# Rescheduling of the reciprocal-square-root refinement and its hi/lo split among the vector engine's tiles in the convolution and layer-norm phase

A Trainium2 kernel in raw Bass, reviewed for correctness before it was run.

## The reference

~~~python
import numpy as np
import jax
import jax.numpy as jnp
def _softmax(x, axis=-1):
    return jax.nn.softmax(x, axis=axis)
def _gelu(x):
    return jax.nn.gelu(x, approximate=True)
def _silu(x):
    return jax.nn.silu(x)
def _sigmoid(x):
    return jax.nn.sigmoid(x)
def _layernorm(x, axis=-1, eps=1e-5):
    m = jnp.mean(x, axis=axis, keepdims=True)
    v = jnp.var(x, axis=axis, keepdims=True)
    return (x - m) / jnp.sqrt(v + eps)
def _scatter_add(tgt, idx, src, axis=0):
    return tgt.at[idx].add(src)
def _segment_sum(src, seg, n):
    return jax.ops.segment_sum(src, seg, n)
kernel_name = 'mk_conv_seq_d1_conv_nchw64_c0af1e'
def setup_inputs(seed: int = 0):
    np.random.seed(seed)
    _w = jnp.asarray
    def _rec_inputs():
        import jax
        import jax.numpy as jnp
        _gk = jax.random.key(seed)
        x = -0.000125 + 0.9999 * jax.random.normal(jax.random.fold_in(_gk, 1), (2, 64, 512, 512), jnp.float32)
        return x
    x = _rec_inputs()
    def _L0_conv_setup():
        import jax, jax.numpy as jnp
        import numpy as np
        from jax import lax
        _REC_LO = np.array([0.23037781330885523, 0.7148465705525415, 0.6308807679295904, -0.02798376941698385, -0.18703481171888114, 0.030841381835986965, 0.032883011666982945, -0.010597401784997278], dtype=np.float32)
        _DEC_LO = _REC_LO[::-1].copy()
        _DEC_HI = (_REC_LO * np.array([-1.0, 1.0] * 4, dtype=np.float32)).copy()
        _FLEN = 8
        _K = 0.1
        _LN_EPS = 1e-05
        def _dwt_last(x):
            pad = [(0, 0)] * (x.ndim - 1) + [(_FLEN - 1, _FLEN - 1)]
            xe = jnp.pad(x, pad, mode='symmetric')[..., 1:]
            L = xe.shape[-1]
            lhs = xe.reshape(-1, 1, L)
            rhs = jnp.stack([jnp.asarray(_DEC_LO[::-1]), jnp.asarray(_DEC_HI[::-1])])[:, None, :]
            y = lax.conv_general_dilated(lhs, rhs, window_strides=(2,), padding='VALID')
            y = y.reshape(x.shape[:-1] + (2, y.shape[-1]))
            return (y[..., 0, :], y[..., 1, :])
        def _dwt_axis(x, axis):
            x = jnp.swapaxes(x, axis, -1)
            a, d = _dwt_last(x)
            return (jnp.swapaxes(a, axis, -1), jnp.swapaxes(d, axis, -1))
        key = jax.random.key(seed)
        k1, k2, k3 = jax.random.split(key, 3)
        B, C, H, W = (2, 64, 512, 512)
        x = jax.random.normal(k1, (B, C, H, W), dtype=jnp.float32)
        conv_w = jax.random.normal(k2, (C, C), dtype=jnp.float32) * (1.0 / np.sqrt(C))
        conv_b = jax.random.normal(k3, (C,), dtype=jnp.float32) * 0.01
        ln_w = jnp.ones((C,), dtype=jnp.float32)
        ln_b = jnp.zeros((C,), dtype=jnp.float32)
        return {'x': x, 'conv_w': conv_w, 'conv_b': conv_b, 'ln_w': ln_w, 'ln_b': ln_b}
    _L0_conv_all = _L0_conv_setup()
    _L0_conv_in = {k: v for k, v in _L0_conv_all.items() if k in ('conv_w', 'conv_b', 'ln_w', 'ln_b', )}
    del _L0_conv_all
    return {
        "x": x,
        "L0_conv_conv_w": _L0_conv_in["conv_w"],
        "L0_conv_conv_b": _L0_conv_in["conv_b"],
        "L0_conv_ln_w": _L0_conv_in["ln_w"],
        "L0_conv_ln_b": _L0_conv_in["ln_b"],
    }
def reference(x, L0_conv_conv_w, L0_conv_conv_b, L0_conv_ln_w, L0_conv_ln_b):
    import jax
    import jax.numpy as jnp
    def _L0_conv_ref(x, conv_w, conv_b, ln_w, ln_b):
        import jax, jax.numpy as jnp
        import numpy as np
        from jax import lax
        _REC_LO = np.array([0.23037781330885523, 0.7148465705525415, 0.6308807679295904, -0.02798376941698385, -0.18703481171888114, 0.030841381835986965, 0.032883011666982945, -0.010597401784997278], dtype=np.float32)
        _DEC_LO = _REC_LO[::-1].copy()
        _DEC_HI = (_REC_LO * np.array([-1.0, 1.0] * 4, dtype=np.float32)).copy()
        _FLEN = 8
        _K = 0.1
        _LN_EPS = 1e-05
        def _dwt_last(x):
            pad = [(0, 0)] * (x.ndim - 1) + [(_FLEN - 1, _FLEN - 1)]
            xe = jnp.pad(x, pad, mode='symmetric')[..., 1:]
            L = xe.shape[-1]
            lhs = xe.reshape(-1, 1, L)
            rhs = jnp.stack([jnp.asarray(_DEC_LO[::-1]), jnp.asarray(_DEC_HI[::-1])])[:, None, :]
            y = lax.conv_general_dilated(lhs, rhs, window_strides=(2,), padding='VALID')
            y = y.reshape(x.shape[:-1] + (2, y.shape[-1]))
            return (y[..., 0, :], y[..., 1, :])
        def _dwt_axis(x, axis):
            x = jnp.swapaxes(x, axis, -1)
            a, d = _dwt_last(x)
            return (jnp.swapaxes(a, axis, -1), jnp.swapaxes(d, axis, -1))
        B, C, H, W = x.shape
        aW, dW = _dwt_last(x)
        _, u_LH = _dwt_axis(aW, -2)
        u_HL, _ = _dwt_axis(dW, -2)
        gm = jnp.sqrt(u_LH ** 2 + u_HL ** 2 + 1e-08)
        g = 1.0 / (1.0 + gm ** 2 / _K ** 2)
        up = lambda t: jax.image.resize(t, (B, C, H, W), method='linear')
        u_k = x + up(g * u_LH) + up(g * u_HL)
        y = jnp.einsum('bchw,oc->bohw', u_k, conv_w) + conv_b[None, :, None, None]
        t = jnp.moveaxis(y, 1, -1)
        mu = jnp.mean(t, axis=-1, keepdims=True)
        var = jnp.mean((t - mu) ** 2, axis=-1, keepdims=True)
        t = (t - mu) / jnp.sqrt(var + _LN_EPS) * ln_w + ln_b
        return jnp.moveaxis(jax.nn.relu(t), -1, 1)
    def _gn(v, G=32, eps=1e-5):
        B_, C_, H_, W_ = v.shape
        g = v.reshape(B_, G, C_ // G, H_, W_)
        m = jnp.mean(g, axis=(2, 3, 4), keepdims=True)
        s = jnp.var(g, axis=(2, 3, 4), keepdims=True)
        return ((g - m) / jnp.sqrt(s + eps)).reshape(v.shape)
    def _ln_c(v, eps=1e-6):
        m = jnp.mean(v, axis=1, keepdims=True)
        s = jnp.var(v, axis=1, keepdims=True)
        return (v - m) / jnp.sqrt(s + eps)
    def _ln_t(v, eps=1e-5):
        m = jnp.mean(v, axis=-1, keepdims=True)
        s = jnp.var(v, axis=-1, keepdims=True)
        return (v - m) / jnp.sqrt(s + eps)
    def _to_tokens(v):
        B_, C_, H_, W_ = v.shape
        return v.reshape(B_, C_, H_ * W_).transpose(0, 2, 1)
    def _from_tokens(t, like):
        B_, C_, H_, W_ = like.shape
        return t.transpose(0, 2, 1).reshape(B_, C_, H_, W_)
    x = _L0_conv_ref(x, L0_conv_conv_w, L0_conv_conv_b, L0_conv_ln_w, L0_conv_ln_b)
    return x
_drawn_inputs = setup_inputs
def setup_inputs(seed=0):
    import zlib
    import numpy as np
    out = dict(_drawn_inputs(seed))
    spreads = {'L0_conv_ln_w': (1.0, 0.2), 'L0_conv_ln_b': (0.0, 0.1)}
    factors = {'L0_conv_conv_b': 5.937}
    for name, (base, spread) in spreads.items():
        noise = np.random.default_rng([zlib.crc32(name.encode()), seed]).standard_normal(out[name].shape)
        drawn = base * np.exp(spread * noise) if base else spread * noise
        out[name] = jnp.asarray(drawn.astype(out[name].dtype))
    for name, factor in factors.items():
        out[name] = (out[name] * factor).astype(out[name].dtype)
    return out
~~~

## The kernel before

This version passed the check below.

~~~python
from contextlib import ExitStack
import concourse.bass as bass
from concourse import mybir
import numpy as np
F32 = mybir.dt.float32
F32R = mybir.dt.float32r
ALU = mybir.AluOpType
ACT = mybir.ActivationFunctionType
AX = mybir.AxisListType
B, C, H, W = 2, 64, 512, 512
P = 128
NIMG = B * C
TAPS = 8
L = (H + TAPS - 1) // 2
NB = H // P
BW = P // 2 + 3
HALF = P + 3
LAP = 2 * HALF - L
K_GATE = 0.1
LN_EPS = 1e-5
GATE_ONE = 1.0 + 1e-8 / K_GATE ** 2
MB = 88
MSTART = [0, MB, 2 * HALF - MB]
MPAD = L + 2
SEG = [(0, 172), (172, 170), (342, 170)]
SEGLOW = [0, 86, L - MB]
PAIRS = L + 1
RG = 4
TPS = B * RG
STEPS = PAIRS // RG
TRIPS = STEPS // 2
WCOLS = 2 * RG
VB = 4
LOW = P // VB // 2
M_LAG = 3
Z_LAG = 5
LAG = 2 * TPS - 1
def filter_bands():
    lo = np.array([0.23037781330885523, 0.7148465705525415, 0.6308807679295904, -0.02798376941698385,
                   -0.18703481171888114, 0.030841381835986965, 0.032883011666982945,
                   -0.010597401784997278], dtype=np.float32)
    hi = (lo * np.array([-1.0, 1.0] * 4, dtype=np.float32))[::-1]
    full = np.zeros((2, L, H), np.float32)
    for f, taps in enumerate((lo, hi)):
        for n in range(L):
            for k in range(TAPS):
                i = 2 * n - (TAPS - 2) + k
                i = -1 - i if i < 0 else 2 * H - 1 - i if i >= H else i
                full[f, n, i] += taps[k]
    bands = np.zeros((P, NB, 2, BW), np.float32)
    for q in range(NB):
        bands[:, q] = full[:, q * BW - 3 * q:q * BW - 3 * q + BW, q * P:(q + 1) * P].transpose(2, 0, 1)
    return bands
def lerp(n):
    s = (n + 0.5) * L / H - 0.5
    i = int(np.floor(s))
    f = s - i
    return i, (0.0 if i < 0 else 1.0 if i + 1 >= L else 1.0 - f), (1.0 if i < 0 else 0.0 if i + 1 >= L else f)
def column_upsampler():
    up = np.zeros((MB, W), np.float32)
    for (w0, n), low in zip(SEG, SEGLOW):
        for w in range(w0, w0 + n):
            i, a, b = lerp(w)
            for k, v in ((i, a), (i + 1, b)):
                if v:
                    up[k - low, w] = v
    return up
def first_row(pair):
    return (8097 * pair - 2000) // 4096
def row_weights():
    f = np.zeros((2, C, PAIRS, 2), np.float32)
    seen = np.zeros(H, int)
    for pair in range(PAIRS):
        for g in range(2):
            h = tile_row(pair) + g
            i, a, b = lerp(h)
            if i + 1 == pair:
                seen[h] += 1
                f[0, :, pair, g], f[1, :, pair, g] = -a, -b
    assert (seen == 1).all()
    return f.reshape(P, 2 * PAIRS)
def tile_row(pair):
    return 0 if pair == 0 else H - 2 if pair == PAIRS - 1 else first_row(pair)
def selectors():
    p = np.arange(P)
    mean = np.zeros((P, TPS // VB, P // VB), np.float32)
    spread = np.zeros((P, TPS, P), np.float32)
    for v in range(TPS // VB):
        for at in (0, LOW):
            mean[p, v, at + 2 * v + p // C] = 1.0 / C
    for t in range(TPS):
        for at in (0, LOW):
            spread[at + P // VB * (t % VB) + 2 * (t // VB) + p // C, t, p] = 1.0
    minus_low = -(p % (P // VB) >= LOW).astype(np.float32)[:, None]
    return mean, spread, minus_low
def build(nc, x, conv_wt, conv_b, ln_w, ln_b, c_bands, c_up, c_rows, c_mean, c_spread, c_low, out):
    m_dram = nc.dram_tensor("m_scratch", (NIMG, MPAD, L), F32, kind="Internal").ap()
    x_img = x.rearrange("b c (q p) w -> (b c) p q w", p=P)
    x_rows_of = x.rearrange("b c h w -> b h c w")
    out_rows_of = out.rearrange("b c h w -> b h c w")
    with ExitStack() as ctx:
        def sb(name, shape, dt=F32):
            return ctx.enter_context(nc.sbuf_tensor(name, shape, dt))
        def sem(name):
            return ctx.enter_context(nc.semaphore(name))
        bands = sb("bands", [P, NB, 2, BW])
        up_in = sb("up_in", [MB, W])
        up_w = sb("up_w", [MB, W], F32R)
        rows_f = sb("rows_f", [P, 2 * PAIRS])
        mean_sel = sb("mean_sel", [P, TPS // VB, P // VB])
        spread_sel = sb("spread_sel", [P, TPS, P], F32R)
        minus_low = sb("minus_low", [P, 1])
        gate_one = sb("gate_one", [P, 1])
        ln_eps = sb("ln_eps", [P, 1])
        zero_row = sb("zero_row", [P, L])
        w_t = sb("w_t", [P, C])
        w_sum = sb("w_sum", [P, 1])
        w_cent = sb("w_cent", [P, C])
        w_blk = sb("w_blk", [P, 2, C])
        b_rows = sb("b_rows", [P, C])
        b_sum = sb("b_sum", [P, 1])
        b_col = sb("b_col", [P, 1])
        b_cent = sb("b_cent", [P, 1])
        lnw_col = sb("lnw_col", [P, 1])
        lnb_col = sb("lnb_col", [P, 1])
        rec = sb("rec", [MB, 2, 3, L])
        resid = sb("resid", [MB, 3, L])
        scaled = sb("scaled", [MB, 3, L])
        x_rows = sb("x_rows", [P, 2, B, RG, W])
        m_out = sb("m_out", [MB, 2, 3, L])
        m_rows = sb("m_rows", [P, 2, B, RG, L])
        w_rows = sb("w_rows", [P, 2, WCOLS, C])
        q_hi = sb("q_hi", [MB, 2, 3, P], F32R)
        q_lo = sb("q_lo", [MB, 2, 3, P], F32R)
        y_sq = sb("y_sq", [P, 2 * VB, W])
        y = sb("y", [P, 2, TPS, W])
        z = sb("z", [P, 2, TPS, W])
        def part(tensor, rows, at, shape):
            dims = [chr(ord("a") + i) for i in range(len(tensor.shape) - 1)]
            flat = tensor[:].rearrange(f"p {' '.join(dims)} -> p ({' '.join(dims)})")
            n = int(np.prod(shape))
            to = [chr(ord("a") + i) for i in range(len(shape))]
            ap = flat[0:rows, at:at + n].rearrange(f"p ({' '.join(to)}) -> p {' '.join(to)}",
                                                   **dict(zip(to[:-1], shape[:-1])))
            return ap, at + n
        x_in, _ = part(y, P, 0, (2, NB, W))
        hfilt, _ = part(x_rows, P, 2 * TPS * W - 2 * NB * 2 * 2 * HALF, (2, NB, 2, 2 * HALF))
        spread_in, _ = part(x_rows, P, 0, (TPS, P))
        sq, _ = part(y_sq, MB, 0, (3, 2, L))
        uv, at = part(z, MB, 0, (2, 3, 2, L))
        det, at = part(z, MB, at, (2, 3, L))
        energy, at = part(z, MB, at, (3, L))
        logd, _ = part(z, MB, at, (3, L))
        var = sb("var", [P, W])
        lvar = sb("lvar", [P, W])
        r_try = sb("r_try", [P, W])
        vr = sb("vr", [P, W])
        vrr = sb("vrr", [P, W])
        rstd = sb("rstd", [P, W])
        r_hi = sb("r_hi", [P, W], F32R)
        r_parts = sb("r_parts", [P, 2, W], F32R)
        banks = ctx.enter_context(nc.psum_tensor("banks", [P, 8, 512], F32))
        bands_in = sem("bands_in")
        const_in = sem("const_in")
        cleared = sem("cleared")
        pads_out = sem("pads_out")
        dve_chain = sem("dve_chain")
        ready = sem("ready")
        x_landed = [sem(f"x_landed{i}") for i in range(2)]
        m_stored = [sem(f"m_stored{i}") for i in range(2)]
        h_done = sem("h_done")
        h_act = sem("h_act")
        h_dve = sem("h_dve")
        folded = sem("folded")
        w_done = sem("w_done")
        uv_done = sem("uv_done")
        sq_done = sem("sq_done")
        det_done = sem("det_done")
        energy_done = sem("energy_done")
        log_done = sem("log_done")
        rec_done = sem("rec_done")
        resid_done = sem("resid_done")
        scaled_done = sem("scaled_done")
        m_done = sem("m_done")
        xr_landed = [[sem(f"xr_landed{i}{b}") for b in range(B)] for i in range(2)]
        mr_landed = [[sem(f"mr_landed{i}{b}") for b in range(B)] for i in range(2)]
        z_stored = [sem(f"z_stored{b}") for b in range(B)]
        wr_done = sem("wr_done")
        q_done = sem("q_done")
        qhi_done = sem("qhi_done")
        q_copied = sem("q_copied")
        y_done = sem("y_done")
        ysq_done = sem("ysq_done")
        y_copied = sem("y_copied")
        v_done = sem("v_done")
        var_done = sem("var_done")
        lvar_done = sem("lvar_done")
        rtry_done = sem("rtry_done")
        vr_done = sem("vr_done")
        vrr_done = sem("vrr_done")
        rstd_done = sem("rstd_done")
        rhi_done = sem("rhi_done")
        r_done = sem("r_done")
        bc_done = sem("bc_done")
        norm_done = sem("norm_done")
        relu_done = [sem(f"relu_done{b}") for b in range(B)]
        NCONST = 10
        WREADY = 1
        block = ctx.enter_context(nc.Block())
        def h_bank(col_block):
            pair = banks[:, 2 * (col_block % 2):2 * (col_block % 2) + 2, 0:2 * HALF]
            return pair.rearrange("p h (f n) -> p h f n", f=2)
        def w_bank(row_block):
            return banks[0:MB, 4 + 2 * (row_block % 2):6 + 2 * (row_block % 2), 0:L]
        def q_bank(t):
            return banks[0:MB, t % 2, 0:3 * P].rearrange("p (s m) -> p s m", s=3)
        def y_bank(t):
            return banks[:, 2 + t % 2, :]
        def v_bank(step):
            return banks[:, 4 + step % 2, :]
        def z_tile(k):
            return z[:, k // TPS % 2, k % TPS, :]
        def bc_bank(t):
            return banks[:, 6 + t % 2, :]
        @block.sync
        def _(sp):
            def load_image(i, u):
                sp.dma_start(x_in[:, u], x_img[i]).then_inc(x_landed[u], 16)
            sp.dma_start(bands[:], c_bands).then_inc(bands_in, 16)
            load_image(0, 0)
            for dst, src in ((up_in[:], c_up), (rows_f[:], c_rows),
                             (mean_sel[:], c_mean), (spread_in, c_spread), (minus_low[:], c_low)):
                sp.dma_start(dst, src).then_inc(const_in, 16)
            sp.dma_start(w_t[:], bass.AP(conv_wt.tensor, 0, [[0, 2], [C, C], [1, C]])).then_inc(const_in, 16)
            for col, src in ((b_col, conv_b), (lnw_col, ln_w), (lnb_col, ln_b)):
                sp.dma_start(col[:], bass.AP(src.tensor, 0, [[0, 2], [1, C], [1, 1]])).then_inc(const_in, 16)
            sp.dma_start(b_rows[:], bass.AP(conv_b.tensor, 0, [[0, P], [1, C]])).then_inc(const_in, 16)
            sp.wait_ge(cleared, 1)
            sp.dma_start(m_dram[:, 0, :], zero_row[:]).then_inc(pads_out, 16)
            sp.dma_start(m_dram[:, MPAD - 1, :], zero_row[:]).then_inc(pads_out, 16)
            load_image(1, 1)
            def store_m(i2, u):
                sp.wait_ge(m_done, 2 * i2 + u + 1)
                for k, at, rows, n in ((0, 0, MB, 0), (1, 0, P - MB, MB),
                                       (1, HALF - MB, L - MB - P, P), (2, 0, MB, L - MB)):
                    sp.dma_start(m_dram[2 * i2 + u, 1 + n:1 + n + rows, :],
                                 m_out[at:at + rows, u, k, :]).then_inc(m_stored[u], 16)
            def images(p, store=True):
                for u in range(2):
                    sp.wait_ge(h_done, 8 * p + NB * u - NB)
                    load_image(2 * p + u, u)
                    if store:
                        store_m(p - M_LAG, u)
            for p in range(1, M_LAG):
                images(p, store=False)
            with sp.Fori(M_LAG, NIMG // 2) as p:
                images(p)
            def load_x(step, u, t):
                b, r = t // RG, t % RG
                pair = RG * step + r
                low = tile_row(pair) if isinstance(step, int) else first_row(pair)
                if not (isinstance(step, int) and step < 2):
                    sp.wait_ge(y_done, TPS * step - 2 * TPS + t + 1)
                sp.dma_start(x_rows[:, u, b, r, :], x_rows_of[b, bass.ds(low, 2)]).then_inc(xr_landed[u][b], 16)
            def load_m(step, u, b):
                if not (isinstance(step, int) and step < 2):
                    sp.wait_ge(q_done, TPS * step - 2 * TPS + RG * b + RG)
                for s in range(2):
                    src = m_dram[b * C:(b + 1) * C, bass.ds(RG * step + s, RG), :]
                    sp.dma_start(m_rows[s * C:(s + 1) * C, u, b], src).then_inc(mr_landed[u][b], 16)
            def store_z(step, u, j):
                b, r = j % B, j // B
                t = RG * b + r
                sp.wait_ge(relu_done[b], 16 * RG * step + 16 * (r + 1))
                sp.wait_ge(z_stored[b], 16 * RG * step + 16 * (r + 1))
                low, rows = first_row(RG * step + r), slice(0, P)
                if isinstance(step, int):
                    low = tile_row(RG * step + r)
                    if RG * step + r == PAIRS - 1:
                        low, rows = H - 1, slice(C, P)
                n = (rows.stop - rows.start) // C
                sp.dma_start(out_rows_of[b, bass.ds(low, n)], z[rows, u, t, :]).then_inc(z_stored[b], 16)
            for t in range(RG):
                load_x(0, 0, t)
            sp.wait_ge(pads_out, 32)
            for u in range(2):
                sp.wait_ge(m_stored[u], 4 * 16 * (C // 2))
            for u in range(2):
                load_m(u, u, 0)
            for i2 in range(NIMG // 2 - M_LAG, NIMG // 2 - 1):
                for u in range(2):
                    store_m(i2, u)
            sp.wait_ge(w_done, 3 * (NIMG - 1))
            for t in range(RG, TPS):
                load_x(0, 0, t)
            sp.wait_ge(w_done, 3 * NIMG)
            for t in range(TPS):
                load_x(1, 1, t)
            for u in range(2):
                store_m(NIMG // 2 - 1, u)
            for u in range(2):
                sp.wait_ge(m_stored[u], 4 * 16 * (NIMG // 2))
            for u in range(2):
                load_m(u, u, 1)
            def step(n, u, store=True):
                for t in range(TPS):
                    if store:
                        store_z(n - Z_LAG, (u - Z_LAG) % 2, t)
                    if t % RG == 0:
                        load_m(n, u, t // RG)
                    load_x(n, u, t)
            for n in range(2, 6):
                step(n, n % 2, store=(n >= Z_LAG))
            with sp.Fori(3, TRIPS) as p:
                for u in range(2):
                    step(2 * p + u, u)
            step(STEPS - 1, 0)
            for n in range(STEPS - Z_LAG, STEPS):
                for j in range(TPS):
                    store_z(n, n % 2, j)
            for b in range(B):
                sp.wait_ge(z_stored[b], 16 * PAIRS + 16)
        @block.tensor
        def _(pe):
            def h_filters(i2, u, first=False):
                pe.wait_ge(x_landed[u], 16 * i2 + 16)
                for q in range(NB):
                    if not (first and q < 2):
                        done = 8 * i2 + NB * u + q - 1
                        pe.wait_ge(h_act, done)
                        pe.wait_ge(h_dve, done)
                    o = h_bank(q)
                    for k in range(NB):
                        n = 64 * (k % 2)
                        last = nc.tensor.matmul(o[:, k // 2, :, n:n + BW], x_in[:, u, k, q * P:(q + 1) * P],
                                                bands[:, k], start=(k % 2 == 0), stop=(k % 2 == 1),
                                                skip_group_check=True)
                    last.then_inc(h_done, 1)
            def w_filters(i2, u, first=False):
                pe.wait_ge(folded, 2 * i2 + u + 1)
                for k in range(3):
                    if not (first and k < 2):
                        done = 6 * i2 + 3 * u + k - 1
                        pe.wait_ge(uv_done, done)
                    o = w_bank(3 * u + k)
                    for f in range(2):
                        for q in range(NB):
                            last = nc.tensor.matmul(o[:, f, 64 * q:64 * q + BW],
                                                    hfilt[:, u, q, 1 - f, MSTART[k]:MSTART[k] + MB],
                                                    bands[:, q, f, :], start=(q == 0), stop=(q == NB - 1),
                                                    skip_group_check=True)
                    last.then_inc(w_done, 1)
            pe.wait_ge(bands_in, 16)
            h_filters(0, 0, first=True)
            h_filters(0, 1)
            w_filters(0, 0, first=True)
            h_filters(1, 0)
            w_filters(0, 1)
            with pe.Fori(1, NIMG // 2 - 1) as p:
                h_filters(p, 1)
                w_filters(p, 0)
                h_filters(p + 1, 0)
                w_filters(p, 1)
            h_filters(NIMG // 2 - 1, 1)
            w_filters(NIMG // 2 - 1, 0)
            w_filters(NIMG // 2 - 1, 1)
            def conv_m(p, k):
                p, k = p + k // (2 * TPS), k % (2 * TPS)
                u, b, r = k // TPS, k % TPS // RG, k % RG
                if r == 0:
                    pe.wait_ge(mr_landed[u][b], 2 * 16 * p + 2 * 16)
                if k % TPS == 0:
                    pe.wait_ge(wr_done, 2 * p + u + 1)
                if not (isinstance(p, int) and p == 0 and k < 2):
                    pe.wait_ge(q_copied, 2 * TPS * p + k - 1)
                for s in range(3):
                    last = nc.tensor.matmul(q_bank(k)[:, s, :], m_rows[:, u, b, r, SEGLOW[s]:SEGLOW[s] + MB],
                                            w_rows[:, u, 2 * r:2 * r + 2, :].rearrange("p g c -> p (g c)"),
                                            start=True, stop=True)
                last.then_inc(q_done, 1)
            def conv(p, k):
                u, b, r = k // TPS, k % TPS // RG, k % RG
                if r == 0:
                    pe.wait_ge(xr_landed[u][b], 16 * RG * p + 16 * RG)
                if not (isinstance(p, int) and p == 0 and k < 2):
                    pe.wait_ge(y_copied, 2 * TPS * p + k - 1)
                o = y_bank(k)
                nc.tensor.matmul(o, w_blk[:].rearrange("p g c -> p (g c)"), x_rows[:, u, b, r, :],
                                 start=True, stop=False, skip_group_check=True)
                pe.wait_ge(q_copied, 2 * TPS * p + k + 1)
                for s, (w0, n) in enumerate(SEG):
                    for part in (q_hi, q_lo):
                        last = nc.tensor.matmul(o[:, w0:w0 + n], part[:, k % 2, s, :], up_w[:, w0:w0 + n],
                                                start=False, stop=(s == 2 and part is q_lo), skip_group_check=True)
                last.then_inc(y_done, 1)
            def variances(p, k):
                u, v = (k % (2 * TPS)) // TPS, k % TPS // VB
                pe.wait_ge(ysq_done, 2 * TPS * p + k + VB)
                if v == 0 and not (isinstance(p, int) and p == 0):
                    pe.wait_ge(var_done, 2 * p + k // TPS - 1)
                for t in range(VB):
                    rows = slice(P // VB * t, P // VB * (t + 1))
                    last = nc.tensor.matmul(v_bank(u)[rows, :], mean_sel[:, v, :], y_sq[:, (k + t) % (2 * VB), :],
                                            start=(v == 0), stop=(v == TPS // VB - 1))
                last.then_inc(v_done, 1)
            def spread(p, k):
                u, t = (k % (2 * TPS)) // TPS, k % TPS
                if t == 0:
                    pe.wait_ge(r_done, 2 * p + k // TPS + 1)
                if not (isinstance(p, int) and p == 0 and k < 2):
                    pe.wait_ge(norm_done, 2 * TPS * p + k - 1)
                nc.tensor.matmul(bc_bank(k), spread_sel[:, t, :], r_parts[:, u, :],
                                 start=True, stop=True).then_inc(bc_done, 1)
            def trip(p, first=False, last=False):
                tiles = TPS if last else 2 * TPS
                for k in range(tiles):
                    if k % VB == 2 and not (first and k == 2):
                        variances(p, k - 2 - VB)
                    if not (last and k == tiles - 1):
                        conv_m(p, k + 1)
                    if k >= LAG:
                        spread(p, k - LAG)
                    elif not first:
                        spread(p - 1, k - LAG + 2 * TPS)
                    conv(p, k)
            pe.wait_ge(ready, WREADY)
            for bank_user in (h_act, h_dve):
                pe.wait_ge(bank_user, NB * NIMG)
            pe.wait_ge(uv_done, 3 * NIMG)
            conv_m(0, 0)
            trip(0, first=True)
            trip(1)
            with pe.Fori(2, TRIPS) as p:
                trip(p)
            trip(TRIPS, last=True)
            variances(TRIPS, TPS - VB)
            for k in range(TPS - LAG, TPS):
                spread(TRIPS, k)
        @block.scalar
        def _(act):
            nc.scalar.preload_act_table_set("natural_log_exp_and_others")
            act.wait_ge(cleared, 1)
            def copy_h(i2, u, q):
                act.wait_ge(h_done, 8 * i2 + NB * u + q + 1)
                if q == 0 and not (isinstance(i2, int) and i2 == 0):
                    act.wait_ge(w_done, 6 * i2 + 3 * u - 3)
                nc.scalar.copy(hfilt[:, u, q, :, 0:HALF], h_bank(q)[:, 0]).then_inc(h_act, 1)
            def copy_uv(i2, u, k):
                act.wait_ge(w_done, 6 * i2 + 3 * u + k + 1)
                if k == 0 and not (isinstance(i2, int) and i2 == 0):
                    act.wait_ge(det_done, 2 * i2 + u - 1)
                    act.wait_ge(sq_done, 2 * i2 + u - 1)
                nc.scalar.copy(uv[:, u, k], w_bank(3 * u + k)).then_inc(uv_done, 1)
            def squares(i2, u):
                act.wait_ge(uv_done, 6 * i2 + 3 * u + 3)
                if not (isinstance(i2, int) and i2 == 0 and u == 0):
                    act.wait_ge(energy_done, 2 * i2 + u)
                nc.scalar.activation(sq, uv[:, u], ACT.Square, scale=1.0 / K_GATE).then_inc(sq_done, 1)
            def log(i2, u):
                act.wait_ge(energy_done, 2 * i2 + u + 1)
                if not (isinstance(i2, int) and i2 == 0 and u == 0):
                    act.wait_ge(rec_done, 2 * i2 + u)
                nc.scalar.activation(logd, energy, ACT.Ln, bias=gate_one[0:MB, :]).then_inc(log_done, 1)
            def exp(i2, u):
                act.wait_ge(log_done, 2 * i2 + u + 1)
                if not (isinstance(i2, int) and i2 == 0):
                    act.wait_ge(m_done, 2 * i2 + u - 1)
                nc.scalar.activation(rec[:, u], logd, ACT.Exp, scale=-1.0).then_inc(rec_done, 1)
            def step(i2, u, before=True, after=True):
                n2, b2, v = i2 + u, i2 - 1 + u, 1 - u
                for q in range(NB):
                    if after:
                        copy_h(n2, v, q)
                    if before and q == 1:
                        squares(b2, v)
                for k in range(3):
                    copy_uv(i2, u, k)
                    if before and k == 0:
                        log(b2, v)
                    if before and k == 1:
                        exp(b2, v)
            for q in range(NB):
                copy_h(0, 0, q)
            step(0, 0, before=False)
            step(0, 1)
            step(1, 0)
            step(1, 1)
            with act.Fori(2, NIMG // 2 - 1) as p:
                step(p, 0)
                step(p, 1)
            step(NIMG // 2 - 1, 0)
            step(NIMG // 2 - 1, 1, after=False)
            squares(NIMG // 2 - 1, 1)
            log(NIMG // 2 - 1, 1)
            exp(NIMG // 2 - 1, 1)
            def copy_q(p, k):
                act.wait_ge(q_done, 2 * TPS * p + k + 1)
                if not (isinstance(p, int) and p == 0 and k < 2):
                    act.wait_ge(y_done, 2 * TPS * p + k - 1)
                nc.scalar.copy(q_hi[:, k % 2], q_bank(k)).then_inc(qhi_done, 1)
            def square_y(p, k):
                act.wait_ge(y_copied, 2 * TPS * p + k + 1)
                if k % VB == 0 and not (isinstance(p, int) and p == 0 and k < 2 * VB):
                    act.wait_ge(v_done, 2 * TPS // VB * p + k // VB - 1)
                nc.scalar.activation(y_sq[:, k % (2 * VB), :], y[:, k // TPS, k % TPS, :], ACT.Square
                                     ).then_inc(ysq_done, 1)
            def first_rsqrt(n, u, first):
                act.wait_ge(v_done, TPS // VB * n + TPS // VB)
                if not first:
                    act.wait_ge(rstd_done, n)
                nc.scalar.activation(lvar[:], v_bank(u), ACT.Ln, bias=ln_eps[:]).then_inc(lvar_done, 1)
                act.wait_ge(lvar_done, n + 1)
                nc.scalar.activation(r_try[:], lvar[:], ACT.Exp, scale=-0.5).then_inc(rtry_done, 1)
            def relu(p, k):
                act.wait_ge(norm_done, 2 * TPS * p + k + 1)
                zt = z_tile(k)
                nc.scalar.activation(zt, zt, ACT.Relu, scale=lnw_col[:], bias=lnb_col[:]
                                 ).then_inc(relu_done[k % TPS // RG], 16)
            def trip(p, first=False, last=False):
                tiles = TPS if last else 2 * TPS
                for k in range(tiles):
                    if not (last and k == tiles - 1):
                        copy_q(p, k + 1)
                    if k % TPS == 2 and not (first and k == 2):
                        first_rsqrt(2 * p + k // TPS - 1, 1 - k // TPS, first)
                    if k >= 1:
                        square_y(p, k - 1)
                    elif not first:
                        square_y(p - 1, 2 * TPS - 1)
                    if k >= LAG:
                        relu(p, k - LAG)
                    elif not first:
                        relu(p - 1, k - LAG + 2 * TPS)
            act.wait_ge(ready, WREADY)
            copy_q(0, 0)
            trip(0, first=True)
            with act.Fori(1, TRIPS) as p:
                trip(p)
            trip(TRIPS, last=True)
            square_y(TRIPS, TPS - 1)
            first_rsqrt(STEPS - 1, 0, False)
            for k in range(TPS - LAG, TPS):
                relu(TRIPS, k)
        @block.vector
        def _(dve):
            nc.vector.memset(gate_one[:], GATE_ONE).then_inc(z_stored[0], 16)
            nc.vector.memset(ln_eps[:], LN_EPS).then_inc(z_stored[1], 16)
            nc.vector.memset(w_blk[:], 0.0)
            nc.vector.memset(zero_row[:], 0.0).then_inc(cleared, 1)
            def copy_h(i2, u, q):
                dve.wait_ge(h_done, 8 * i2 + NB * u + q + 1)
                if q == 0 and not (isinstance(i2, int) and i2 == 0):
                    dve.wait_ge(w_done, 6 * i2 + 3 * u - 3)
                nc.vector.tensor_copy(hfilt[:, u, q, :, HALF:2 * HALF], h_bank(q)[:, 1]).then_inc(h_dve, 1)
            def fold(i2, u):
                dve.wait_ge(h_act, 8 * i2 + NB * u + NB)
                dve.wait_ge(h_dve, 8 * i2 + NB * u + NB)
                both = hfilt[:, u, :, :, HALF:HALF + LAP]
                nc.vector.tensor_tensor(both, both, hfilt[:, u, :, :, HALF - LAP:HALF], ALU.add).then_inc(folded, 1)
            def detail(i2, u):
                dve.wait_ge(uv_done, 6 * i2 + 3 * u + 3)
                if not (isinstance(i2, int) and i2 == 0):
                    dve.wait_ge(scaled_done, 2 * i2 + u - 1)
                nc.vector.tensor_tensor(det[:, u], uv[:, u, :, 0, :], uv[:, u, :, 1, :], ALU.add).then_inc(det_done, 1)
            def energies(i2, u):
                dve.wait_ge(sq_done, 2 * i2 + u + 1)
                if not (isinstance(i2, int) and i2 == 0 and u == 0):
                    dve.wait_ge(resid_done, 2 * i2 + u)
                nc.vector.tensor_tensor(energy, sq[:, :, 0, :], sq[:, :, 1, :], ALU.add).then_inc(energy_done, 1)
            def gate(i2, u, part):
                n = 2 * i2 + u + 1
                if part == 0:
                    dve.wait_ge(rec_done, n)
                    nc.vector.scalar_tensor_tensor(resid[:], energy, GATE_ONE, rec[:, u],
                                                   ALU.add, ALU.mult).then_inc(resid_done, 1)
                if part == 1:
                    dve.wait_ge(resid_done, n)
                    dve.wait_ge(det_done, n)
                    nc.vector.scalar_tensor_tensor(scaled[:], resid[:], -2.0, det[:, u],
                                                   ALU.add, ALU.mult).then_inc(scaled_done, 1)
                if part == 2:
                    dve.wait_ge(scaled_done, n)
                    if not (isinstance(i2, int) and i2 == 0):
                        dve.wait_ge(m_stored[u], 4 * 16 * i2)
                    nc.vector.tensor_tensor(m_out[:, u], scaled[:], rec[:, u], ALU.mult).then_inc(m_done, 1)
            def step(i2, u, before=True, after=True):
                n2, b2, v = i2 + u, i2 - 1 + u, 1 - u
                two_before = not (isinstance(i2, int) and i2 == 0)
                for q in range(NB):
                    if after:
                        copy_h(n2, v, q)
                    if two_before and q == 1:
                        gate(i2 - 1, u, 0)
                    if before and q == 2:
                        energies(b2, v)
                if after:
                    fold(n2, v)
                if before:
                    detail(b2, v)
                if two_before:
                    gate(i2 - 1, u, 1)
                    gate(i2 - 1, u, 2)
            for q in range(NB):
                copy_h(0, 0, q)
            fold(0, 0)
            dve.wait_ge(const_in, 16 * NCONST)
            nc.vector.tensor_copy(spread_sel[:], spread_in)
            nc.vector.tensor_copy(up_w[:], up_in[:])
            nc.vector.reduce_sum(w_sum[:], w_t[:], AX.X)
            nc.vector.reduce_sum(b_sum[:], b_rows[:], AX.X).then_inc(dve_chain, 1)
            dve.wait_ge(dve_chain, 1)
            nc.vector.scalar_tensor_tensor(w_cent[:], w_sum[:].to_broadcast([P, C]), -1.0 / C, w_t[:],
                                           ALU.mult, ALU.add)
            nc.vector.scalar_tensor_tensor(b_cent[:], b_sum[:], -1.0 / C, b_col[:], ALU.mult, ALU.add
                                           ).then_inc(dve_chain, 1)
            dve.wait_ge(dve_chain, 2)
            for g in range(2):
                half = slice(g * C, (g + 1) * C)
                last = nc.vector.tensor_copy(w_blk[half, g, :], w_cent[half, :])
            last.then_inc(ready, 1)
            step(0, 0, before=False)
            step(0, 1)
            step(1, 0)
            step(1, 1)
            with dve.Fori(2, NIMG // 2 - 1) as p:
                step(p, 0)
                step(p, 1)
            step(NIMG // 2 - 1, 0)
            step(NIMG // 2 - 1, 1, after=False)
            for part in range(3):
                gate(NIMG // 2 - 1, 0, part)
            energies(NIMG // 2 - 1, 1)
            detail(NIMG // 2 - 1, 1)
            for part in range(3):
                gate(NIMG // 2 - 1, 1, part)
            def row_weights_of(p, u, first=False):
                if not first:
                    dve.wait_ge(q_done, 2 * TPS * p + TPS * u - TPS)
                f = rows_f[:, bass.ds((2 * p + u) * WCOLS, WCOLS)]
                nc.vector.tensor_tensor(w_rows[:, u], f.unsqueeze(2).to_broadcast([P, WCOLS, C]),
                                        w_cent[:].unsqueeze(1).to_broadcast([P, WCOLS, C]),
                                        ALU.mult).then_inc(wr_done, 1)
            def copy_y(p, k):
                dve.wait_ge(y_done, 2 * TPS * p + k + 1)
                if k % TPS == 0 and not (isinstance(p, int) and p == 0):
                    dve.wait_ge(ysq_done, 2 * TPS * p + k - TPS)
                nc.vector.tensor_scalar(y[:, k // TPS, k % TPS, :], y_bank(k), b_cent[:], None,
                                        ALU.add).then_inc(y_copied, 1)
            def split_q(p, k):
                dve.wait_ge(qhi_done, 2 * TPS * p + k + 1)
                if not (isinstance(p, int) and p == 0 and k < 2):
                    dve.wait_ge(y_done, 2 * TPS * p + k - 1)
                nc.vector.tensor_tensor(q_lo[:, k % 2], q_bank(k), q_hi[:, k % 2].bitcast(F32),
                                        ALU.subtract).then_inc(q_copied, 1)
            def read_variance(n, u, first):
                dve.wait_ge(lvar_done, n + 1)
                if not first:
                    dve.wait_ge(vr_done, n)
                nc.vector.tensor_scalar(var[:], v_bank(u), LN_EPS, None, ALU.add).then_inc(var_done, 1)
            def newton(n, part):
                if part == 0:
                    dve.wait_ge(rtry_done, n + 1)
                    dve.wait_ge(var_done, n + 1)
                    nc.vector.tensor_tensor(vr[:], var[:], r_try[:], ALU.mult).then_inc(vr_done, 1)
                if part == 1:
                    dve.wait_ge(vr_done, n + 1)
                    nc.vector.scalar_tensor_tensor(vrr[:], vr[:], -0.5, r_try[:],
                                                   ALU.mult, ALU.mult).then_inc(vrr_done, 1)
                if part == 2:
                    dve.wait_ge(vrr_done, n + 1)
                    nc.vector.scalar_tensor_tensor(rstd[:], vrr[:], 1.5, r_try[:],
                                                   ALU.add, ALU.mult).then_inc(rstd_done, 1)
            def split_r(n, u, part):
                if part == 0:
                    dve.wait_ge(rstd_done, n + 1)
                    if not (isinstance(n, int) and n == 0):
                        dve.wait_ge(r_done, n)
                    nc.vector.tensor_copy(r_hi[:], rstd[:]).then_inc(rhi_done, 1)
                if part == 1:
                    dve.wait_ge(rhi_done, n + 1)
                    if not (isinstance(n, int) and n < 2):
                        dve.wait_ge(bc_done, TPS * (n - 1))
                    nc.vector.scalar_tensor_tensor(r_parts[:, u, :], r_hi[:].bitcast(F32), minus_low[:], rstd[:],
                                                   ALU.mult, ALU.add).then_inc(r_done, 1)
            def normalise(p, k):
                k2, step = k % (2 * TPS), 2 * p + k // TPS
                dve.wait_ge(bc_done, 2 * TPS * p + k + 1)
                if not (isinstance(step, int) and step < 2):
                    dve.wait_ge(z_stored[k2 % TPS // RG], 16 * RG * step + 16 * (k2 % RG + 2) - 16 * 2 * RG)
                nc.vector.tensor_tensor(z_tile(k), bc_bank(k), y[:, k2 // TPS, k2 % TPS, :], ALU.mult).then_inc(norm_done, 1)
            def trip(p, first=False, last=False):
                tiles = TPS if last else 2 * TPS
                for k in range(tiles):
                    u, at = k // TPS, k % TPS
                    n = 2 * p + u - 1
                    stats = not (first and k < TPS)
                    if not (last and k == tiles - 1):
                        split_q(p, k + 1)
                    if at == 1 and not last:
                        row_weights_of(p + u, 1 - u, first and u == 0)
                    if stats and at == 2:
                        read_variance(n, 1 - u, first)
                    if stats and at == 3:
                        newton(n, 0)
                    if stats and at == 4:
                        newton(n, 1)
                    if stats and at == 5:
                        newton(n, 2)
                    if stats and at == 6:
                        split_r(n, 1 - u, 0)
                    if k >= LAG:
                        normalise(p, k - LAG)
                    elif not first:
                        normalise(p - 1, k - LAG + 2 * TPS)
                    if stats and at == 6:
                        split_r(n, 1 - u, 1)
                    copy_y(p, k)
            row_weights_of(0, 0, first=True)
            split_q(0, 0)
            trip(0, first=True)
            trip(1)
            with dve.Fori(2, TRIPS) as p:
                trip(p)
            trip(TRIPS, last=True)
            read_variance(STEPS - 1, 0, False)
            for part in range(3):
                newton(STEPS - 1, part)
            for part in range(2):
                split_r(STEPS - 1, 0, part)
            for k in range(TPS - LAG, TPS):
                normalise(TRIPS, k)
_INS = ['x', 'L0_conv_conv_w', 'L0_conv_conv_b', 'L0_conv_ln_w', 'L0_conv_ln_b']
_OUTS = [((B, C, H, W), 'float32')]
def kernel(**inputs):
    import numpy as _np
    import concourse.bacc as _bacc
    from concourse import mybir as _mybir
    from concourse.bass_utils import run_bass_kernel_spmd as _run
    nc = _bacc.Bacc("TRN2", target_bir_lowering=False, num_devices=1)
    arrays, args = {}, []
    given = [(name, inputs[name]) for name in _INS]
    given[1] = ("conv_w_transposed", _np.asarray(given[1][1]).T)
    mean, spread, minus_low = selectors()
    given += [("bands", filter_bands()), ("up", column_upsampler()), ("rows", row_weights()),
              ("mean", mean), ("spread", spread), ("minus_low", minus_low)]
    for name, a in given:
        a = _np.ascontiguousarray(a)
        arrays[f"in_{name}_dram"] = a
        args.append(nc.dram_tensor(f"in_{name}_dram", a.shape, _mybir.dt.from_np(a.dtype), kind="ExternalInput").ap())
    for i, (shape, dtype) in enumerate(_OUTS):
        dt = _mybir.dt.from_np(_np.dtype(dtype))
        args.append(nc.dram_tensor(f"out_{i}_dram", shape, dt, kind="ExternalOutput").ap())
    build(nc, *args)
    r = _run(nc, [arrays], core_ids=[0])
    got = tuple(r.results[0][f"out_{i}_dram"] for i in range(len(_OUTS)))
    return got[0]
~~~

## The change

The second phase computes the variances of a step's eight tiles together, refines a rough rsqrt from the scalar engine with one Newton iteration, splits it into two float32r parts and lets the tensor engine broadcast it. The change starts that chain one tile earlier on the vector engine. The first Newton product follows the variance read in the same tile, after that tile's `normalise`; the remaining operations each move up by one tile. `r_parts` is then ready a full tile sooner before the first `spread` of the step needs it, with the arithmetic unchanged.

~~~diff
--- before.py
+++ after.py
@@ -700,20 +700,20 @@
                         row_weights_of(p + u, 1 - u, first and u == 0)
                     if stats and at == 2:
                         read_variance(n, 1 - u, first)
                     if stats and at == 3:
-                        newton(n, 0)
+                        newton(n, 1)
                     if stats and at == 4:
-                        newton(n, 1)
+                        newton(n, 2)
                     if stats and at == 5:
-                        newton(n, 2)
-                    if stats and at == 6:
                         split_r(n, 1 - u, 0)
                     if k >= LAG:
                         normalise(p, k - LAG)
                     elif not first:
                         normalise(p - 1, k - LAG + 2 * TPS)
-                    if stats and at == 6:
+                    if stats and at == 2:
+                        newton(n, 0)
+                    if stats and at == 5:
                         split_r(n, 1 - u, 1)
                     copy_y(p, k)
             row_weights_of(0, 0, first=True)
             split_q(0, 0)
~~~

## The check

The check is the build for the chip, then a run in the instruction-level simulator with its race detector on. The run must end, and the outputs must be finite and agree with the reference within bounds. The ways it can end:

A. it passes
B. a data race: two accesses to the same memory (SBUF, PSUM or DRAM) that nothing orders, a PSUM bank conflict among them
C. a semaphore race: a wait that different increments can meet, or an increment or clear that is not ordered with a wait and can change what the wait sees
D. deadlock or hang: instructions wait on each other for ever, whether the build finds the cycle, the simulator stops, or the run times out
E. NaN or inf turns up in an output or on the way
F. wrong values: finite, but they differ from the reference by more than the check allows
G. a read of memory that was never written or still holds another tile's data, or an access out of bounds
H. the build refuses the kernel: no space, an operand or instruction that the hardware rules do not allow, or a check of the builder such as low-precision accumulation
I. the chip stops the program with an error

## The review, before the run

The edit reorders DVE instructions only. No operand, semaphore target or increment changes. Let K be the global tile number (8 per step, `LAG` = 15). For step n, `read_variance` stays at K = 8n+10. `newton` 0, 1, 2 now sit at 8n+10, 8n+11, 8n+12, and both halves of `split_r` at 8n+13. Before, they ran from 8n+11 to 8n+14.

**Deadlock at the new `newton(n, 0)`.** This is the place that deserves the least trust, because DVE now waits for `rtry_done` in the same tile as ACT's `first_rsqrt`, ahead of `copy_y(8n+10)`.
- ACT at K = 8n+10 runs `copy_q(8n+11)`, then `first_rsqrt`, then `square_y` and `relu`. `relu` comes later, so it cannot block the rsqrt.
- `copy_q(8n+11)` needs `q_done` 8n+12 and `y_done` 8n+10. `conv_m(8n+11)` needs `q_copied` 8n+10, which DVE gave at K = 8n+8. `conv(8n+9)` needs `q_copied` 8n+10 and `y_copied` 8n+8, both earlier.
- `first_rsqrt` needs `v_done` 2n+2. PE's `variances` at K = 8n+10 waits for `ysq_done` 8n+8, so for the square of tile 8n+7, which ACT does at K = 8n+8.
- `act.wait_ge(rstd_done, n)` is met by `newton(n-1, 2)` at K = 8n+4.
- `normalise(8n-5)`, placed before it, needs `spread(8n-5)`, which needs `norm_done` 8n-6, given at K = 8n+8.

Nothing in this chain depends on `copy_y(8n+10)`, so there is no cycle.

**`r_parts`.** The write waits for `bc_done` ≥ 8(n-1), meaning all spreads of step n-2, the last user of that half. Those spreads run at PE tiles 8n-1 to 8n+6, before 8n+13. The first reader is `spread(8n)` at 8n+15, behind `pe.wait_ge(r_done, ...)` for n+1. The skip for n < 2 is right, since each half is then fresh.

**`rstd`.** `newton(n, 2)` overwrites what `split_r(n-1, 1)` read, with no direct `r_done` wait. `normalise(8n-8)` at K = 8n+7 waits for a `bc_done` whose spread waited for `r_done` ≥ n. The overwrite at 8n+12 is still after that. In the tail, tile 504 is normalised at K = 519, which covers step 63 before `newton(64, 2)`.

**`r_try`, `lvar`.** ACT rewrites them only after `rstd_done` ≥ n. The Newton waits chain `vr_done`, `vrr_done` and `rstd_done`, so all three reads are over.

**`var`, `vr`, `vrr`, `r_hi`.**
- `read_variance` waits for `vr_done` ≥ n before reusing `var`, and `newton(n, 0)` waits for `var_done` n+1, so the close read after write is fenced.
- `lvar_done` n+1 implies `rstd_done` n, which frees `vr` and `vrr`.
- `split_r` part 0 waits for `r_done` n before rewriting `r_hi`, and part 1 waits for `rhi_done` n+1.

**PSUM.** `v_bank` is read by ACT and then by DVE behind `lvar_done`. PE reuses it behind `var_done`. The bank accesses in `read_variance`, `normalise` and `copy_y` keep their order, and the moved operations touch only SBUF.

**Counts and edges.** Each Newton and split part still runs once per step. Trip 0 covers n = 0 at k = 10 to 13. Trip 1 covers n = 1 and 2, and the loop covers 3 to 62. The last trip has eight tiles and reaches at = 5 for n = 63. The tail does n = 64. The `first` handling matches ACT's `not (first and k == 2)`. No semaphore gains a second producer.

**Numerics, layout and build.** The operands, dtypes and formula are unchanged: var·r, then -0.5·vr·r, then (vrr+1.5)·r. `split_r` still follows `newton` 2, and every buffer is written before its first read.

Chances: A 95%, B 2%, C 0.5%, D 1.5%, E 0.2%, F 0.4%, G 0.2%, H 0.1%, I 0.1%.

Forecast: A

## The result

The version failed with a data race.

~~~text
RaceCondition: Single-core race (core 0)
WRITE(y) without proper synchronization with prior op READ(y) which is DVE instruction #3283, but this WRITE is only synchronized with DVE instructions through #3282.
Prior Instruction I-3958 : DVE TensorTensor wait:S[z_stored1]>=3920 out=[dt.float32@z_set+3584:[[8192, 128], [1, 512]]] in=[dt.float32@banks_set+3584:[[4096, 128], [1, 512]], dt.float32@y_set+3584:[[8192, 128], [1, 512]]] op=AluOpType.mult  update:S[norm_done]++1
Current Instruction I-3965 : DVE TensorScalarPtr wait:S[y_done]>=520 out=[dt.float32@y_set+3584:[[8192, 128], [1, 512]]] in=[dt.float32@banks_set+1536:[[4096, 128], [1, 512]], dt.float32@b_cent_set:[[1, 128], [1, 1]]] op0=AluOpType.add reverse0=False op1=AluOpType.bypass reverse1=False apply_transpose=False is_tensor_scalar_addr=False is_scalar_tensor_tensor=False is_tensor_tensor_scan=False negate_second_output=False  update:S[y_copied]++1
~~~

## The repair

A later version passed the same check. Against the failing version:

~~~diff
--- before.py
+++ after.py
@@ -644,6 +644,8 @@
                 dve.wait_ge(y_done, 2 * TPS * p + k + 1)
                 if k % TPS == 0 and not (isinstance(p, int) and p == 0):
                     dve.wait_ge(ysq_done, 2 * TPS * p + k - TPS)
+                if not (isinstance(p, int) and p == 0):
+                    dve.wait_ge(norm_done, 2 * TPS * p + k - 2 * TPS + 1)
                 nc.vector.tensor_scalar(y[:, k // TPS, k % TPS, :], y_bank(k), b_cent[:], None,
                                         ALU.add).then_inc(y_copied, 1)
             def split_q(p, k):
~~~

## Why

The fault is a lost write-after-read order on `y`, at one tile only. Write K for the global tile number 16p + k. `PAIRS` is 260, so `STEPS` is 65, `TRIPS` is 32 and the last tile is K = 519.

**The two accesses.** The writer waits for `y_done` ≥ 520, so it is `copy_y(32, 7)`, K = 519. It writes slot `y[:, 0, 7, :]`, float offset 7·512 = 3584. The reader waits for `z_stored1` ≥ 3920. For k2 = 7 the formula in `normalise` gives 64·step − 48, so step = 62: this is `normalise(31, 7)`, tile 503, which uses the same slot. With `LAG` = 15 it runs in the vector engine's tile 518. The write follows one tile later with no wait that covers the read.

**What orders the other tiles.** `copy_y` has no wait on `norm_done`. For an ordinary tile K in trips 1 to 32, the order is carried through the scalar engine:
- `relu(K-16)` in tile K−1 waits for the `norm_done` of `normalise(K-16)`.
- The scalar engine's next instruction with a result is `copy_q(K+1)`.
- `split_q(K+1)`, at the head of the vector engine's tile K, waits for its `qhi_done`.

At K = 519 the line `if not (last and k == tiles - 1):` drops `split_q`, and that chain is gone.

**What covered tile 519 before.** `split_r(n, 1 - u, 1)` for n = 63 stood in tile 518, after `normalise(503)`. Its increment takes `r_done` to 64. `spread(31, 8)` has t = 0 and waits for `r_done` ≥ 64, and `normalise(504)` waits for that spread's `bc_done`. `normalise(504)` precedes `copy_y(519)` in tile 519, so the read was covered by accident.

**What the change did.** `if stats and at == 5:` puts that `split_r` half in tile 517, before `normalise(503)`. `r_done` 64 no longer says anything about the read. The latest proof left is `y_done` 520. `conv(519)` gives it after waiting for `q_copied` ≥ 520, which is `split_q(519)`.

The message agrees exactly. Counted from one, the vector engine executes 3307 data instructions over the run, 1292 of them before the second phase. `normalise(503)` has 24 after it, so it is #3283, and `split_q(519)` just before it is #3282. The write is "only synchronized with DVE instructions through #3282".

**The repair.** It adds `dve.wait_ge(norm_done, 2 * TPS * p + k - 2 * TPS + 1)` to `copy_y`. At K = 519 the target is 504, which is met only when `normalise(503)` has finished. It names the read that owns the slot, so it cures the missing order and does not merely silence the check. It cannot block, since `normalise(K-16)` stands earlier in the same queue. The guard `p == 0` is right, because trip 0 writes each of the sixteen slots once, before any `normalise` has read it. By the trace above the wait is redundant at every tile but 519. The earlier Newton chain stays as the change made it, so the Newton lines were not at fault in themselves.

Moving only the second `split_r` half back to `at == 6` should also restore the old order (not run), but it would leave `y` resting on an unrelated semaphore.

The evidence does not show whether values would have been wrong, because the run ended at the race.

## On a chip

Harm on a chip is not shown and looks unlikely: by the code, `copy_y(518)` and `normalise(504)` lie between the read and the write in the same queue. The Trainium skill's "VectorE: DVE Perf Modes" reports that one intervening instruction cured the stale reads it measured between consecutive instructions of this engine. That measurement is of a read after a write, so for this write after a read nothing shown decides.

## The review in hindsight

The review gave B 2% and passed over `y`. Its opening statement, "The edit reorders DVE instructions only. No operand, semaphore target or increment changes.", is true of the diff; the step that went wrong is what it drew from it. For the reuse of SBUF it then traced only the buffers of the rsqrt chain. What an increment proves depends on its place in the queue, and `r_done` was moved ahead of `normalise` without asking what else had leaned on it.

The chain was already in hand: for `rstd` the review followed `r_done` through `spread` and `bc_done`, and even named tile 504 at K = 519.

Under "Counts and edges" it noted that the last trip has eight tiles, but not that `if not (last and k == tiles - 1):` removes `split_q` from the eighth. Asking what lets `copy_y` reuse a slot would have shown a missing `norm_done` wait, and then that tile 519 had only the moved increment.

Its trace against a deadlock and its account of `rstd`, `var` and `r_parts` conflict with nothing in the result.

## What to carry to other kernels

When an instruction that increments a semaphore moves earlier in its queue, list the instructions it used to follow and no longer does: for every waiter on that semaphore, direct or through other engines, this increment no longer proves that they finished. Check buffers that the moved instruction never touches, such as a ring slot reused without a wait on its last reader. Repeat the check at the first and last trips, where a skipped instruction can remove the link that orders every other trip. A direct wait on the last reader's own semaphore takes the order off the place of an unrelated instruction; its target still has to be checked when the reader or the writer moves.
